# A change to a kernel

A Trainium2 kernel in raw Bass. Each change is traced through the code before it is run; then its result is given, and at the end why.

## The inputs

From the reference program:

~~~python
kernel_name = 'mk_audio_tower_d1_tok_audfeat512_r4_345cf1'
~~~

The reference program's inputs, by name, type and shape:

~~~text
x: float32 [8, 750, 80]
L0_tok_W: float32 [128, 400]
L0_tok_b: float32 [128]
L0_tok_gamma: float32 [128]
L0_tok_beta: float32 [128]
L0_ffn_fc1_w: float32 [512, 128]
L0_ffn_fc1_b: float32 [512]
L0_ffn_fc2_w: float32 [64, 512]
L0_ffn_fc2_b: float32 [64]
~~~

## The kernel

This version passes the check below. Parts that the changes do not touch are left out, as marked.

~~~python
import concourse.bass as bass
from concourse import mybir
from contextlib import ExitStack
FP32 = mybir.dt.float32
F32R = mybir.dt.float32r
FP16 = mybir.dt.float16
ALU = mybir.AluOpType
ACT = mybir.ActivationFunctionType
B, L, D = 8, 750, 80
TAPS = 5
C = 128
HID = 512
T = L - (TAPS - 1)
NP = T // 2
P = 128
EPS = 1e-5
NB = -(-NP // P)
NT = 2 * NB
ROWS = [min(P, NP - P * j) for j in range(NB)]
NPE = NP + 1
TPAD = NP + P * NB
ZW = 2 * NPE + P
PF = 2 * D
PB = PF - P
SPAN = 3
NPX = L // 2
XROWS = [min(P, NPX - P * j) for j in range(NB)]
XW = P + SPAN * PB
WPAD = D + P + SPAN * PF
X_DMAS = 5
KC = HID // P
CH = C // 2
RSQRT_STEPS = 11
LN_STEPS = 5 + RSQRT_STEPS
WARM_START = 9
SHIFT = -64.0
def tower_kernel(nc, x, tok_w, tok_b, tok_gamma, tok_beta, fc1_w, fc1_b, fc2_w, fc2_b, consts, out):
    ctx = ExitStack()
    with ctx:
        def sb(name, shape, dt=FP32):
            return ctx.enter_context(nc.sbuf_tensor(name, shape, dt))
        def ps(name, shape, dt=FP32):
            return ctx.enter_context(nc.psum_tensor(name, shape, dt))
        def sem(name):
            return ctx.enter_context(nc.semaphore(name))
# ... lines 46 to 48 left out
        ident = sb("ident", [P, P])[:, :]
        ident16 = sb("ident16", [P, P], FP16)
# ... lines 51 to 53 left out
        gamma_c = sb("gamma_c", [P, 1])
        beta_c = sb("beta_c", [P, 1])
# ... lines 56 to 59 left out
        shift_c = sb("shift_c", [P, 1])
# ... lines 61 to 63 left out
        fc1_hi = sb("fc1_hi", [P, HID], F32R)
        fc1_lo = sb("fc1_lo", [P, HID], F32R)
        fc2_hl = sb("fc2_hl", [P, KC, 2, CH], F32R)
        xin = [sb(f"xin{u}", [P, NB, XW]) for u in range(2)]
        xa_hi = [sb(f"xa_hi{u}", [P, NPX + 1], F32R) for u in range(2)]
        xa_lo = [sb(f"xa_lo{u}", [P, NPX + 1], F32R) for u in range(2)]
        xb_hi = [sb(f"xb_hi{u}", [SPAN * PB, NPE], F32R) for u in range(2)]
        xb_lo = [sb(f"xb_lo{u}", [SPAN * PB, NPE], F32R) for u in range(2)]
        y = sb("y", [C, (B - 1) * T + TPAD])
        bn = sb("bn", [C, 2 * B, 6])
        bn_mv = sb("bn_mv", [C, 2])
        bn_var = sb("bn_var", [C, 1])
        bn_y = sb("bn_y", [C, 8])
        bn_off = sb("bn_off", [C, 1])
        bn_scale = sb("bn_scale", [C, 1])
        bn_shift = sb("bn_shift", [C, 1])
        h_ch = sb("h_ch", [C, TPAD])
        h = [sb(f"h{u}", [P, NT, C]) for u in range(2)]
        z = [sb(f"z{u}", [P, NT, C + 1]) for u in range(2)]
        z_hi = sb("z_hi", [P, NT, C], FP16)
        z_lo = sb("z_lo", [P, NT, C], FP16)
        zt_hi = sb("zt_hi", [C, ZW], FP16)
        zt_lo = sb("zt_lo", [C, ZW], FP16)
# ... lines 87 to 90 left out
        ln = sb("ln", [P, 2 * NT, 6])
# ... lines 92 to 95 left out
        ln_mean = sb("ln_mean", [P, 2 * NT])
        ln_y = sb("ln_y", [P, 8, 2 * NT])
        ln_rstd = sb("ln_rstd", [P, 2 * NT])
        ln_off = sb("ln_off", [P, NT])
# ... lines 100 to 105 left out
        g_hi = [sb(f"g_hi{u}", [P, KC, NPE], F32R) for u in range(2)]
        g_lo = [sb(f"g_lo{u}", [P, KC, NPE], F32R) for u in range(2)]
        u_sb = [sb(f"u_sb{u}", [P, NB * P]) for u in range(2)]
        o = [sb(f"o{u}", [P, NB, 2, C]) for u in range(2)]
        bank03 = ps("bank03", [P, 4, 512])
        bank45 = ps("bank45", [P, 2, 512])
        bank67 = ps("bank67", [P, 2, 512])
        wt_ps = bank03[:, 0:2, :].rearrange("p a (g c) -> p a g c", c=C)
        fc1t_ps, fold_ps = bank03[:, 2, :], bank03[:, 3, :]
        fc2t_ps = bank03[:, 0, 0:KC * CH]
        xa_ps, xb_ps = bank67[:, 0, 0:NPX], bank67[0:SPAN * PB, 1, 0:NP]
        y_ps = bank45
        s_ps = bank03.rearrange("p (u a) n -> p u a n", u=2)
        o_ps = bank45
        h_ps = bank67.rearrange("p a n -> p (a n)")[:, 0:NT * C].rearrange("p (t c) -> p t c", c=C)
        zt_ps = bank67.bitcast(FP16)
        ll_ps = bank67[:, 0, 0:NPE]
        f_ps = bank03
        u_ps = bank67
        d_ps = bank45
# ... lines 126 to 131 left out
        col_in = sem("col_in")
# ... lines 133 to 136 left out
        ident16_ok = sem("ident16_ok")
        wb_ok = sem("wb_ok")
        wt_tr = sem("wt_tr")
        w_hi_ok, w_lo_ok = sem("w_hi_ok"), sem("w_lo_ok")
        x_tr = sem("x_tr")
        x_hi_ok, x_lo_ok = sem("x_hi_ok"), sem("x_lo_ok")
        xb_hi0_ok = sem("xb_hi0_ok")
        y_mm = sem("y_mm")
        y_ok = sem("y_ok")
        y_st = sem("y_st")
        bn_step = sem("bn_step")
        bn_ok = sem("bn_ok")
        fct_tr = sem("fct_tr")
        fct_ok = sem("fct_ok")
        table_ok = sem("table_ok")
        fold_mm = sem("fold_mm")
        fold_ok = sem("fold_ok")
        h_ch_ok = sem("h_ch_ok")
        h_tr = sem("h_tr")
        h_ok = sem("h_ok")
        st2_ok = sem("st2_ok")
        off_ok = sem("off_ok")
        ln_step = sem("ln_step")
        z_ok, z_hi_ok, z_lo_ok = sem("z_ok"), sem("z_hi_ok"), sem("z_lo_ok")
        z_tr = sem("z_tr")
        zt_hi_ok, zt_lo_ok = sem("zt_hi_ok"), sem("zt_lo_ok")
# ... lines 163 to 169 left out
        ll_t_ok = sem("ll_t_ok")
# ... lines 171 to 178 left out
        FULL = P * (NB - 1)
        def tile_cols(i):
            return (i // NB) * NP + (i % NB) * P
# ... lines 182 to 228 left out
        def _(pool):
# ... lines 230 to 241 left out
            pool.memset(u_sb[0][:, NPE:], 0.0)
            pool.memset(u_sb[1][:, NPE:], 0.0).then_inc(r_ok, 1)
            for u in range(2):
                pool.memset(z[u][:, :, C:C + 1], 1.0).then_inc(cleared, 1)
            def residual(b):
                pool.wait_ge(n_ok, b + 1)
                pool.tensor_tensor(r[:, b, :, :].rearrange("p t c -> p (t c)"),
                                   h2[:, :, :].rearrange("p t c -> p (t c)"),
                                   n[:, :, :].rearrange("p t c -> p (t c)"), ALU.add).then_inc(r_ok, 1)
            with pool.Fori(0, B - 1) as b:
                residual(b)
# ... lines 253 to 268 left out
        def _(pe):
            def keep_warm(products):
                for _ in range(products):
                    nc.tensor.matmul(warm_ps, warm[:, 0:P], warm[:, :], start=True, stop=True)
            def transpose_w(par):
                off = D * (1 - par)
                for s in range(SPAN):
                    nc.tensor.transpose(wt_ps[:, par, s, :], wpad[:, off + PF * s:off + PF * s + P], ident)
                if par == 0:
                    pe.wait_ge(wb_ok, 1)
                nc.tensor.transpose(wt_ps[0:SPAN * PB, par, SPAN, :],
                                    wb[:, par, :, :].rearrange("p s n -> p (s n)"), ident).then_inc(wt_tr, 1)
            def transpose_x(b, u, turn):
                pe.wait_ge(x_in[u], 16 * X_DMAS * (turn + 1))
                if not (isinstance(b, int) and b == 0):
                    pe.wait_ge(x_lo_ok, b)
                for j in range(NB):
                    nc.tensor.transpose(xa_ps[:, P * j:P * j + XROWS[j]], xin[u][0:XROWS[j], j, 0:P],
                                        ident[0:XROWS[j], 0:XROWS[j]])
                for j in range(NB):
                    last = nc.tensor.transpose(xb_ps[:, P * j:P * j + ROWS[j]], xin[u][0:ROWS[j], j, P:XW],
                                               ident[0:ROWS[j], 0:ROWS[j]])
                last.then_inc(x_tr, 1)
            def context_products(b, u):
                for par in range(2):
                    if not (isinstance(b, int) and b == 0):
                        pe.wait_ge(y_ok, 2 * b - 1 + par)
                    k = 0
                    for w, (xa, xb), ready in ((w_hi, (xa_hi, xb_hi), x_hi_ok), (w_hi, (xa_lo, xb_lo), x_lo_ok),
                                               (w_lo, (xa_hi, xb_hi), None)):
                        if par == 0 and ready is not None:
                            pe.wait_ge(ready, b + 1)
                        if ready is None and isinstance(b, int) and b == 0:
                            pe.wait_ge(w_lo_ok, par + 1)
                        for s in range(SPAN + 1):
                            if s < SPAN:
                                lhs, rhs = w[:, par, s, :], xa[u][:, s:s + NPE]
                            else:
                                lhs, rhs = w[0:SPAN * PB, par, s, :], xb[u][:, :]
                            last = nc.tensor.matmul(y_ps[:, par, 0:NPE], lhs, rhs,
                                                    start=(k == 0), stop=(k == 3 * (SPAN + 1) - 1))
                            k += 1
                    last.then_inc(y_mm, 1)
                    if par == 0 and isinstance(b, int) and b == 0:
                        transpose_x(1, 1, 0)
                        pe.wait_ge(w_hi_ok, 2)
# ... lines 315 to 318 left out
            pe.wait_ge(cleared, 2)
            transpose_w(0)
            transpose_x(0, 0, 0)
            transpose_w(1)
            pe.wait_ge(w_hi_ok, 1)
            pe.wait_ge(xb_hi0_ok, 1)
            pe.wait_ge(cleared, 4)
            context_products(0, 0)
            with pe.Fori(0, B // 2 - 1) as i:
# ... lines 328 to 340 left out
            last.then_inc(fct_tr, 1)
            pe.wait_ge(fct_ok, 1)
            nc.tensor.matmul(fold_ps, interp2, fc1_t[:, :], start=True, stop=True).then_inc(fold_mm, 1)
            def transpose_h(b):
                pe.wait_ge(h_ch_ok, b + 1)
                if isinstance(b, int) and b == 0:
                    pe.wait_ge(x_lo_ok, B)
                else:
                    pe.wait_ge(zt_hi_ok, b)
                    pe.wait_ge(zt_lo_ok, b)
                    if not (isinstance(b, int) and b == 1):
                        pe.wait_ge(ll_t_ok, b - 1)
                for i in range(NT):
                    at = tile_cols(i)
                    last = nc.tensor.transpose(h_ps[:, i, :], h_ch[:, at:at + P], ident)
                last.then_inc(h_tr, 1)
            def transpose_z(b):
                pe.wait_ge(z_hi_ok, b + 1)
                for part, zs in enumerate((z_hi, z_lo)):
                    if part:
                        pe.wait_ge(z_lo_ok, b + 1)
                    for i in range(NT):
                        par, j = i // NB, i % NB
                        rows = min(P, NPE - P * j)
                        at = par * NPE + P * j
                        last = nc.tensor.transpose(zt_ps[:, part, at:at + rows], zs[0:rows, i, :],
                                                   ident16[0:rows, 0:rows])
                    last.then_inc(z_tr, 1)
            def transpose_ll(b, dst):
                pe.wait_ge(ll_lo_ok, b + 1)
                for j in range(NB):
                    rows = min(P, NPE - P * j)
                    last = nc.tensor.transpose(dst[:, P * j:P * j + rows],
                                               ll_hl[0:rows, j, :, :].rearrange("p a c -> p (a c)").bitcast(FP32),
                                               ident[0:rows, 0:rows])
                last.then_inc(ll_tr, 1)
# ... lines 377 to 387 left out
            def attend(b, zu, i):
                par, j = i // NB, i % NB
                if j == 0:
                    if isinstance(b, int) and b == 0:
                        pe.wait_ge(y_ok, 2 * B)
                    else:
                        pe.wait_ge(h2_ok, 2 * b - 1 + par)
                for k in range(NT):
                    if i == 0:
                        pe.wait_ge(e_ok, NT * b + k + 1)
                    rows = ROWS[k % NB]
                    last = nc.tensor.matmul(o_ps[:, par, j * (C + 1):(j + 1) * (C + 1)],
                                            e[0:rows, k, tile_cols(i):tile_cols(i) + P],
                                            z[zu][0:rows, k, :], start=(k == 0), stop=(k == NT - 1))
                if j == NB - 1:
                    last.then_inc(o_mm, 1)
            def hidden(b):
                pe.wait_ge(ll_t_ok, b + 2)
                for k in range(KC):
                    if isinstance(b, int) and b == 0:
                        pe.wait_ge(e_ok, B * NT)
                    else:
                        pe.wait_ge(g_ok, KC * b - (KC - 1) + k)
                    rhs = ll_t[:, b, :]
                    nc.tensor.matmul(f_ps[:, k, 0:NPE], fc1_hi[:, P * k:P * k + P], rhs, start=True, stop=False)
                    nc.tensor.matmul(f_ps[:, k, 0:NPE], fc1_lo[:, P * k:P * k + P], rhs, start=False, stop=True)\
                      .then_inc(f_mm, 1)
            def attention(b, u, first=False, last=False):
                pe.wait_ge(zt_hi_ok, b + 1)
                pe.wait_ge(zt_lo_ok, b + 1)
                scores(b, 0)
                scores(b, 1)
                if not last:
                    transpose_h(b + 1)
                for i in range(2, NT):
                    scores(b, i)
                attend(b, u, 0)
                attend(b, u, 1)
                if last:
                    hidden(0)
                attend(b, u, 2)
                attend(b, u, 3)
                if last:
                    hidden(1)
                else:
                    pe.wait_ge(h_ok, b + 2)
                    transpose_z(b + 1)
                attend(b, u, 4)
                if not first:
                    if not last:
                        pe.wait_ge(zt_hi_ok, b + 2)
                    transpose_ll(b - 1, ll_ps)
                attend(b, u, 5)
            pe.wait_ge(ident16_ok, 1)
            transpose_h(0)
            pe.wait_ge(h_ok, 1)
            transpose_z(0)
            pe.wait_ge(fold_ok, 1)
            attention(0, 0, first=True)
            with pe.Fori(0, B // 2 - 1) as i:
                attention(2 * i + 1, 1)
# ... lines 449 to 498 left out
        def _(act):
            act.dma_start(ident, consts[:, 2 * P:3 * P]).then_inc(ident_in, 16)
            act.dma_start(wpad[:, D:D + TAPS * D], tok_w).then_inc(w_in, 16)
            act.wait_ge(cleared, 1)
            nc.scalar.activation(bn_off[:, :], shift_c[:, :], ACT.Exp).then_inc(table_ok, 1)
            nc.scalar.activation(ln_off[:, 0:1], shift_c[:, :], ACT.Copy).then_inc(ll_t_ok, 1)
            def weights_hi(par):
                act.wait_ge(wt_tr, par + 1)
                nc.scalar.activation(w_hi[:, par, 0:SPAN, :], wt_ps[:, par, 0:SPAN, :], ACT.Copy)
                nc.scalar.activation(w_hi[0:SPAN * PB, par, SPAN, :], wt_ps[0:SPAN * PB, par, SPAN, :], ACT.Copy)\
                  .then_inc(w_hi_ok, 1)
            def frames_hi(b, u):
                act.wait_ge(x_tr, b + 1)
                if not (isinstance(b, int) and b < 2):
                    act.wait_ge(y_mm, 2 * b - 2)
                last = nc.scalar.activation(xa_hi[u][:, 0:NPX], xa_ps, ACT.Copy)
                if not (isinstance(b, int) and b == 0):
                    last = nc.scalar.activation(xb_hi[u][:, 0:NP], xb_ps, ACT.Copy)
                last.then_inc(x_hi_ok, 1)
            def relu(b):
                for par in range(2):
                    act.wait_ge(y_mm, 2 * b + par + 1)
                    nc.scalar.activation(y[:, bass.ds(b * T + par * NP, NP)], y_ps[:, par, 0:NP], ACT.Relu,
                                         bias=bias_c[:, :]).then_inc(y_ok, 1)
            weights_hi(0)
            frames_hi(0, 0)
# ... lines 525 to 533 left out
            relu(B - 1)
            nc.scalar.activation(ident16[:, :], ident, ACT.Copy).then_inc(ident16_ok, 1)
            act.wait_ge(col_in, 16 * (3 + KC))
            act.wait_ge(fct_tr, 1)
            nc.scalar.activation(fc1_t[:, :], fc1t_ps, ACT.Copy).then_inc(fct_ok, 1)
            nc.scalar.activation(fc2_hl[:, :, 0, :], fc2t_ps.rearrange("p (k c) -> p k c", c=CH), ACT.Copy)\
              .then_inc(fct_ok, 1)
            act.wait_ge(fold_mm, 1)
            nc.scalar.activation(fc1_hi[:, :], fold_ps, ACT.Copy).then_inc(fct_ok, 1)
            def normalise_channels(b):
                if isinstance(b, int) and b == 0:
                    act.wait_ge(bn_ok, 2)
                else:
                    act.wait_ge(h_tr, b)
                nc.scalar.activation(h_ch[:, :], y[:, bass.ds(b * T, TPAD)], ACT.Identity,
                                     bias=bn_shift[:, :], scale=bn_scale[:, :]).then_inc(h_ch_ok, 1)
            def copy_h(b, u):
                act.wait_ge(h_tr, b + 1)
                if not (isinstance(b, int) and b < 2):
                    act.wait_ge(h2_ok, 2 * b - 2)
                nc.scalar.activation(h[u][:, :, :], h_ps, ACT.Copy).then_inc(h_ok, 1)
            def exponentials(b, i):
                act.wait_ge(s_mm, NT * b + i + 1)
                if i == 0 and not (isinstance(b, int) and b == 0):
                    act.wait_ge(o_mm, 2 * b)
                nc.scalar.activation(e[:, i, 0:T].rearrange("p (a n) -> p a n", a=2), s_ps[:, i % 2, :, 0:NP],
                                     ACT.Exp, bias=shift_c[:, :]).then_inc(e_ok, 1)
            def copy_zt_hi(b):
                act.wait_ge(z_tr, 2 * b + 1)
                if not (isinstance(b, int) and b == 0):
                    act.wait_ge(s_mm, NT * b)
                nc.scalar.activation(zt_hi[:, 0:2 * NPE], zt_ps[:, 0, 0:2 * NPE], ACT.Copy).then_inc(zt_hi_ok, 1)
# ... lines 566 to 572 left out
            def copy_ll(b, src):
                act.wait_ge(ll_tr, b + 2)
                nc.scalar.activation(ll_t[:, b, :], src, ACT.Copy).then_inc(ll_t_ok, 1)
            def attention(b, u, first=False, last=False):
                exponentials(b, 0)
                exponentials(b, 1)
                if not last:
                    copy_h(b + 1, 1 - u)
                for i in range(2, NT):
                    exponentials(b, i)
                if not last and not (isinstance(b, int) and b == B - 2):
                    normalise_channels(b + 2)
                if not first:
                    second_norm(b - 1)
                if not last:
                    copy_zt_hi(b + 1)
                if last:
                    gelu(0, 0)
                    gelu(1, 1)
                if not first:
                    copy_ll(b - 1, ll_ps)
            def gelu(b, u):
                for k in range(KC):
# ... lines 596 to 603 left out
                    if k > 0:
                        act.wait_ge(g_ok, KC * b + k)
                        nc.scalar.activation(g_hi[u][:, k - 1, :], g[u][:, k - 1, :], ACT.Copy)\
                          .then_inc(g_hi_act, 1)
            normalise_channels(0)
            copy_h(0, 0)
            normalise_channels(1)
            copy_zt_hi(0)
            attention(0, 0, first=True)
            with act.Fori(0, B // 2 - 2) as i:
                attention(2 * i + 1, 1)
# ... lines 615 to 626 left out
        def _(dve):
# ... lines 628 to 634 left out
                    wb[:, par, :, :], wpad[:, at:at + SPAN * PF].rearrange("p (s n) -> p s n", n=PF)[:, :, 0:PB])
            last.then_inc(wb_ok, 1)
            def frames_lo(b, u):
                dve.wait_ge(x_hi_ok, b + 1)
                nc.vector.tensor_tensor(xa_lo[u][:, 0:NPX], xa_ps, xa_hi[u][:, 0:NPX].bitcast(FP32), ALU.subtract)
                nc.vector.tensor_tensor(xb_lo[u][:, 0:NP], xb_ps, xb_hi[u][:, 0:NP].bitcast(FP32), ALU.subtract)\
                  .then_inc(x_lo_ok, 1)
            def channel_stats(b):
                for par in range(2):
                    dve.wait_ge(y_ok, 2 * b + par + 1)
                    nc.vector.bn_stats(bn[:, bass.ds(2 * b + par, 1), :].rearrange("p a s -> p (a s)"),
                                       y[:, bass.ds(b * T + par * NP, NP)]).then_inc(y_st, 1)
            def weights_lo(par):
                dve.wait_ge(w_hi_ok, par + 1)
                nc.vector.tensor_tensor(w_lo[:, par, 0:SPAN, :], wt_ps[:, par, 0:SPAN, :],
                                        w_hi[:, par, 0:SPAN, :].bitcast(FP32), ALU.subtract)
                nc.vector.tensor_tensor(w_lo[0:SPAN * PB, par, SPAN, :], wt_ps[0:SPAN * PB, par, SPAN, :],
                                        w_hi[0:SPAN * PB, par, SPAN, :].bitcast(FP32), ALU.subtract)\
                  .then_inc(w_lo_ok, 1)
            dve.wait_ge(x_tr, 1)
            nc.vector.tensor_copy(xb_hi[0][:, 0:NP], xb_ps).then_inc(xb_hi0_ok, 1)
            dve.wait_ge(xb_hi0_ok, 1)
            frames_lo(0, 0)
            weights_lo(0)
            weights_lo(1)
# ... lines 660 to 664 left out
                frames_lo(2 * i + 3, 1)
                channel_stats(2 * i + 2)
            channel_stats(B - 1)
            def rsqrt(out, v, y, scale, done, at):
                def link(instruction):
                    nonlocal at
                    at = at + 1
                    instruction.then_inc(done, 1)
                    dve.wait_ge(done, at)
                I32 = mybir.dt.int32
                link(nc.vector.tensor_scalar(y[0].bitcast(I32), v.bitcast(I32), 1, None, ALU.logical_shift_right))
                link(nc.vector.tensor_scalar(y[1].bitcast(I32), y[0].bitcast(I32), -1.0, float(0x5F3759DF),
                                             ALU.mult, ALU.add))
                for k, s in ((1, 1.0), (3, 1.0), (5, scale)):
                    dst = out if k == 5 else y[k + 2]
                    link(nc.vector.tensor_tensor(y[0], y[k], y[k], ALU.mult))
                    link(nc.vector.scalar_tensor_tensor(y[k + 1], y[0], -0.5 * s, v, ALU.mult, ALU.mult))
                    link(nc.vector.scalar_tensor_tensor(dst, y[k + 1], 1.5 * s, y[k], ALU.add, ALU.mult))
            dve.wait_ge(y_st, 2 * B)
            dve.wait_ge(col_in, 16 * (3 + KC))
            nc.vector.bn_aggr(bn_mv[:, :], bn[:, :, :].rearrange("p a s -> p (a s)")).then_inc(bn_step, 1)
            dve.wait_ge(bn_step, 1)
            nc.vector.tensor_scalar_add(bn_var[:, :], bn_mv[:, 1:2], EPS).then_inc(bn_step, 1)
            dve.wait_ge(bn_step, 2)
            rsqrt(bn_y[:, 7:8], bn_var[:, :], [bn_y[:, k:k + 1] for k in range(7)], 1.0, bn_step, 2)
            nc.vector.tensor_tensor(bn_scale[:, :], bn_y[:, 7:8], gamma_c[:, :], ALU.mult).then_inc(bn_ok, 1)
            dve.wait_ge(bn_ok, 1)
            dve.wait_ge(table_ok, 1)
            nc.vector.tensor_tensor(bn_off[:, :], bn_mv[:, 0:1], bn_scale[:, :], ALU.mult)\
              .then_inc(bn_step, 1)
            dve.wait_ge(bn_step, 2 + RSQRT_STEPS + 1)
            nc.vector.tensor_tensor(bn_shift[:, :], beta_c[:, :], bn_off[:, :], ALU.subtract)\
              .then_inc(bn_ok, 1)
            def feed_forward_lows():
                dve.wait_ge(fct_ok, 3)
                nc.vector.tensor_tensor(fc2_hl[:, :, 1, :], fc2t_ps.rearrange("p (k c) -> p k c", c=CH),
                                        fc2_hl[:, :, 0, :].bitcast(FP32), ALU.subtract)
                nc.vector.tensor_tensor(fc1_lo[:, :], fold_ps, fc1_hi[:, :].bitcast(FP32), ALU.subtract)\
                  .then_inc(fold_ok, 1)
            def add_attention(b, u):
                for par in range(2):
                    dve.wait_ge(o_mm, 2 * b + par + 1)
# ... lines 707 to 720 left out
            def first_stats(b, u):
                dve.wait_ge(h_ok, b + 1)
                for i in range(NT):
                    last = nc.vector.bn_stats(ln[:, NT + i, :], h[u][:, i, :])
                last.then_inc(st2_ok, 1)
            def layer_norms(lo, hi, turn, stats):
                at = LN_STEPS * turn
                dve.wait_ge(st2_ok, stats)
                nc.vector.tensor_tensor(ln_dif[:, lo:hi], ln[:, lo:hi, 1], ln[:, lo:hi, 4], ALU.subtract)\
                  .then_inc(ln_step, 1)
                nc.vector.tensor_tensor(ln_sum[:, lo:hi, :], ln[:, lo:hi, 1:3], ln[:, lo:hi, 4:6], ALU.add)\
                  .then_inc(ln_step, 1)
                dve.wait_ge(ln_step, at + 1)
                nc.vector.scalar_tensor_tensor(ln_sq[:, lo:hi], ln_dif[:, lo:hi], C / 4.0, ln_dif[:, lo:hi],
                                               ALU.mult, ALU.mult).then_inc(ln_step, 1)
                dve.wait_ge(ln_step, at + 3)
                nc.vector.scalar_tensor_tensor(ln_var[:, lo:hi], ln_sq[:, lo:hi], C * EPS, ln_sum[:, lo:hi, 1],
                                               ALU.add, ALU.add).then_inc(ln_step, 1)
                nc.vector.tensor_scalar(ln_mean[:, lo:hi], ln_sum[:, lo:hi, 0], 0.5, None, ALU.mult)\
                  .then_inc(ln_step, 1)
                dve.wait_ge(ln_step, at + 5)
                rsqrt(ln_rstd[:, lo:hi], ln_var[:, lo:hi], [ln_y[:, k, lo:hi] for k in range(7)],
                      float(C) ** 0.5, ln_step, at + 5)
            def second_offsets():
                nc.vector.scalar_tensor_tensor(ln_off[:, :], ln_mean[:, 0:NT], -1.0, ln_rstd[:, 0:NT],
                                               ALU.mult, ALU.mult).then_inc(off_ok, 1)
            def band(b):
                dve.wait_ge(n_ok, b + 1)
                nc.vector.tensor_tensor(q[:, :, :], n[:, 0:NB, :], n[:, NB:NT, :], ALU.add).then_inc(q_ok, 1)
                dve.wait_ge(q_ok, b + 1)
                qv = q[:, :, :].rearrange("p j (c two) -> p j c two", two=2)
                nc.vector.tensor_tensor(ll2[:, :, :], qv[:, :, :, 0], qv[:, :, :, 1], ALU.add).then_inc(ll2_ok, 1)
                dve.wait_ge(ll2_ok, b + 1)
                dve.wait_ge(ll_tr, b + 1)
                nc.vector.tensor_scalar(ll_hl[:, :, 0, :], ll2[:, :, :], 0.5, None, ALU.mult).then_inc(ll_hi_ok, 1)
                dve.wait_ge(ll_hi_ok, b + 1)
                nc.vector.scalar_tensor_tensor(ll_hl[:, :, 1, :], ll2[:, :, :], 0.5,
                                               ll_hl[:, :, 0, :].bitcast(FP32), ALU.mult, ALU.subtract)\
                  .then_inc(ll_lo_ok, 1)
            def first_norm(b, u):
                if not (isinstance(b, int) and b < 2):
                    dve.wait_ge(o_mm, 2 * b - 2)
                for i in range(NT):
                    last = nc.vector.tensor_scalar(z[u][:, i, 0:C], h[u][:, i, :], ln_mean[:, NT + i:NT + i + 1],
                                                   ln_rstd[:, NT + i:NT + i + 1], ALU.subtract, ALU.mult)
                last.then_inc(z_ok, 1)
                dve.wait_ge(z_ok, b + 1)
                if not (isinstance(b, int) and b == 0):
                    dve.wait_ge(z_tr, 2 * b)
                nc.vector.tensor_copy(z_hi[:, :, :], z[u][:, :, 0:C]).then_inc(z_hi_ok, 1)
                dve.wait_ge(z_hi_ok, b + 1)
                nc.vector.tensor_tensor(z_lo[:, :, :], z[u][:, :, 0:C], z_hi[:, :, :], ALU.subtract)\
                  .then_inc(z_lo_ok, 1)
            def copy_zt_lo(b):
                if not (isinstance(b, int) and b == 0):
                    dve.wait_ge(s_mm, NT * b)
                dve.wait_ge(z_tr, 2 * b + 2)
                nc.vector.tensor_copy(zt_lo[:, 0:2 * NPE], zt_ps[:, 1, 0:2 * NPE]).then_inc(zt_lo_ok, 1)
            def attention(b, u, first=False, last=False):
                if not first:
                    add_attention(b - 1, 1 - u)
                if not last:
                    first_stats(b + 1, 1 - u)
                layer_norms(NT if first else 0, NT if last else 2 * NT, b + 1, 2 * b + 2 if not last else 2 * B - 1)
                if not first:
                    second_offsets()
                if not last:
                    first_norm(b + 1, 1 - u)
                if not first:
                    band(b - 1)
                if not last:
                    copy_zt_lo(b + 1)
            feed_forward_lows()
            first_stats(0, 0)
            layer_norms(NT, 2 * NT, 0, 1)
            first_norm(0, 0)
            copy_zt_lo(0)
            attention(0, 0, first=True)
            with dve.Fori(0, B // 2 - 1) as i:
                attention(2 * i + 1, 1)
# ... lines 801 to 853 left out
_INS = ['x', 'L0_tok_W', 'L0_tok_b', 'L0_tok_gamma', 'L0_tok_beta', 'L0_ffn_fc1_w', 'L0_ffn_fc1_b',
# ... lines 855 to 866 left out
def kernel(**inputs):
# ... lines 868 to 876 left out
    for name, a in arrays.items():
        args.append(nc.dram_tensor(name, a.shape, _mybir.dt.from_np(a.dtype), kind="ExternalInput").ap())
    args.append(nc.dram_tensor("out", (B, T, C), _mybir.dt.float32, kind="ExternalOutput").ap())
# ... lines 880 to 883 left out
~~~

## The check

Each version is built for the chip and then run in the instruction-level simulator with its race detector on. The run must end, and the outputs must be finite and agree with the reference within bounds. A version can fail by a data race, a semaphore race, a deadlock, NaN or inf, wrong values, a read of memory that it has not written, or a refusal by the build. The simulator fills memory that was never written with NaN and refuses most reads of bytes that still belong to an earlier tile. The race detector takes semaphore waits and drains, with what follows from them, as order. Queue order serves between TensorE's matmuls and transposes, except in the row-tile case below; on another engine it does not order a compute instruction's write after an earlier compute instruction's read, whatever the distance. It also counts as data races, when nothing orders them, two engines on one PSUM bank and 32-partition quadrant, reads included; two matmuls from different row tiles of one tiling mode into one bank and quadrant; and two Pool instructions in which different Q7 cores both read or both write the same 16 partitions, the cores being counted from each operand's start partition. A wait on an engine's compute instruction covers its earlier compute instructions. Most reads of SBUF or PSUM bytes last written under another tensor's name are refused, padding included.

## Change 1, to the kernel above

~~~diff
--- before.py
+++ after.py
@@ -30,9 +30,10 @@
 X_DMAS = 5
 KC = HID // P
 CH = C // 2
-RSQRT_STEPS = 11
+RSQRT_STEPS = 10
 LN_STEPS = 5 + RSQRT_STEPS
 WARM_START = 9
+WARM_NORM, WARM_Z = 12, 18
 SHIFT = -64.0
 def tower_kernel(nc, x, tok_w, tok_b, tok_gamma, tok_beta, fc1_w, fc1_b, fc2_w, fc2_b, consts, out):
     ctx = ExitStack()
@@ -74,7 +75,8 @@
         bn_mv = sb("bn_mv", [C, 2])
         bn_var = sb("bn_var", [C, 1])
         bn_y = sb("bn_y", [C, 8])
-        bn_off = sb("bn_off", [C, 1])
+        bn_half = sb("bn_half", [C, 1])
+        bn_mean_neg = sb("bn_mean_neg", [C, 1])
         bn_scale = sb("bn_scale", [C, 1])
         bn_shift = sb("bn_shift", [C, 1])
         h_ch = sb("h_ch", [C, TPAD])
@@ -106,6 +108,8 @@
         g_hi = [sb(f"g_hi{u}", [P, KC, NPE], F32R) for u in range(2)]
         g_lo = [sb(f"g_lo{u}", [P, KC, NPE], F32R) for u in range(2)]
         u_sb = [sb(f"u_sb{u}", [P, NB * P]) for u in range(2)]
+        fc2_raw = g[0][:, 0, 0:KC * CH]
+        fc1_raw = g[0][:, 1:3, :].rearrange("p k n -> p (k n)")[:, 0:HID]
         o = [sb(f"o{u}", [P, NB, 2, C]) for u in range(2)]
         bank03 = ps("bank03", [P, 4, 512])
         bank45 = ps("bank45", [P, 2, 512])
@@ -119,6 +123,9 @@
         o_ps = bank45
         h_ps = bank67.rearrange("p a n -> p (a n)")[:, 0:NT * C].rearrange("p (t c) -> p t c", c=C)
         zt_ps = bank67.bitcast(FP16)
+        h0_ps = bank67[:, :, 0:NB * C].rearrange("p a (j c) -> p a j c", c=C)
+        zt0_ps = [[bank67[:, par, :].bitcast(FP16)[:, 0:NPE] for par in range(2)],
+                  [bank03[:, 2 + par, :].bitcast(FP16)[:, 0:NPE] for par in range(2)]]
         ll_ps = bank67[:, 0, 0:NPE]
         f_ps = bank03
         u_ps = bank67
@@ -140,7 +147,7 @@
         w_hi_ok, w_lo_ok = sem("w_hi_ok"), sem("w_lo_ok")
         x_tr = sem("x_tr")
         x_hi_ok, x_lo_ok = sem("x_hi_ok"), sem("x_lo_ok")
-        xb_hi0_ok = sem("xb_hi0_ok")
+        xa0_tr, xa0_hi_ok = sem("xa0_tr"), sem("xa0_hi_ok")
         y_mm = sem("y_mm")
         y_ok = sem("y_ok")
         y_st = sem("y_st")
@@ -150,10 +157,15 @@
         fct_ok = sem("fct_ok")
         table_ok = sem("table_ok")
         fold_mm = sem("fold_mm")
+        folded_ok = sem("folded_ok")
         fold_ok = sem("fold_ok")
         h_ch_ok = sem("h_ch_ok")
         h_tr = sem("h_tr")
         h_ok = sem("h_ok")
+        h_ch_odd_ok, h_even_tr = sem("h_ch_odd_ok"), sem("h_even_tr")
+        st_even_ok = sem("st_even_ok")
+        off0_ok, z_odd_ok, z_hi_odd_ok = sem("off0_ok"), sem("z_odd_ok"), sem("z_hi_odd_ok")
+        z_lo_even_ok, z_even_tr = sem("z_lo_even_ok"), sem("z_even_tr")
         st2_ok = sem("st2_ok")
         off_ok = sem("off_ok")
         ln_step = sem("ln_step")
@@ -243,6 +255,11 @@
             pool.memset(u_sb[1][:, NPE:], 0.0).then_inc(r_ok, 1)
             for u in range(2):
                 pool.memset(z[u][:, :, C:C + 1], 1.0).then_inc(cleared, 1)
+            pool.wait_ge(folded_ok, 1)
+            pool.tensor_tensor(fc2_hl[:, :, 1, :], fc2_raw.rearrange("p (k c) -> p k c", c=CH),
+                               fc2_hl[:, :, 0, :].bitcast(FP32), ALU.subtract)
+            pool.tensor_tensor(fc1_lo[:, :], fc1_raw, fc1_hi[:, :].bitcast(FP32), ALU.subtract)\
+                .then_inc(fold_ok, 1)
             def residual(b):
                 pool.wait_ge(n_ok, b + 1)
                 pool.tensor_tensor(r[:, b, :, :].rearrange("p t c -> p (t c)"),
@@ -283,8 +300,10 @@
                 if not (isinstance(b, int) and b == 0):
                     pe.wait_ge(x_lo_ok, b)
                 for j in range(NB):
-                    nc.tensor.transpose(xa_ps[:, P * j:P * j + XROWS[j]], xin[u][0:XROWS[j], j, 0:P],
-                                        ident[0:XROWS[j], 0:XROWS[j]])
+                    last = nc.tensor.transpose(xa_ps[:, P * j:P * j + XROWS[j]], xin[u][0:XROWS[j], j, 0:P],
+                                               ident[0:XROWS[j], 0:XROWS[j]])
+                if isinstance(b, int) and b == 0:
+                    last.then_inc(xa0_tr, 1)
                 for j in range(NB):
                     last = nc.tensor.transpose(xb_ps[:, P * j:P * j + ROWS[j]], xin[u][0:ROWS[j], j, P:XW],
                                                ident[0:ROWS[j], 0:ROWS[j]])
@@ -296,7 +315,8 @@
                     k = 0
                     for w, (xa, xb), ready in ((w_hi, (xa_hi, xb_hi), x_hi_ok), (w_hi, (xa_lo, xb_lo), x_lo_ok),
                                                (w_lo, (xa_hi, xb_hi), None)):
-                        if par == 0 and ready is not None:
+                        first = isinstance(b, int) and b == 0 and par == 0 and k == 0
+                        if par == 0 and ready is not None and not first:
                             pe.wait_ge(ready, b + 1)
                         if ready is None and isinstance(b, int) and b == 0:
                             pe.wait_ge(w_lo_ok, par + 1)
@@ -304,10 +324,14 @@
                             if s < SPAN:
                                 lhs, rhs = w[:, par, s, :], xa[u][:, s:s + NPE]
                             else:
+                                if first:
+                                    pe.wait_ge(x_hi_ok, 1)
                                 lhs, rhs = w[0:SPAN * PB, par, s, :], xb[u][:, :]
                             last = nc.tensor.matmul(y_ps[:, par, 0:NPE], lhs, rhs,
                                                     start=(k == 0), stop=(k == 3 * (SPAN + 1) - 1))
                             k += 1
+                        if first:
+                            transpose_w(1)
                     last.then_inc(y_mm, 1)
                     if par == 0 and isinstance(b, int) and b == 0:
                         transpose_x(1, 1, 0)
@@ -319,9 +343,8 @@
             pe.wait_ge(cleared, 2)
             transpose_w(0)
             transpose_x(0, 0, 0)
-            transpose_w(1)
             pe.wait_ge(w_hi_ok, 1)
-            pe.wait_ge(xb_hi0_ok, 1)
+            pe.wait_ge(xa0_hi_ok, 1)
             pe.wait_ge(cleared, 4)
             context_products(0, 0)
             with pe.Fori(0, B // 2 - 1) as i:
@@ -341,15 +364,41 @@
             last.then_inc(fct_tr, 1)
             pe.wait_ge(fct_ok, 1)
             nc.tensor.matmul(fold_ps, interp2, fc1_t[:, :], start=True, stop=True).then_inc(fold_mm, 1)
+            def start_attention():
+                pe.wait_ge(y_ok, 2 * B)
+                keep_warm(WARM_NORM)
+                pe.wait_ge(x_lo_ok, B)
+                for par in range(2):
+                    if par == 0:
+                        pe.wait_ge(h_ch_ok, 1)
+                    else:
+                        pe.wait_ge(h_ch_odd_ok, 1)
+                    for j in range(NB):
+                        at = par * NP + P * j
+                        last = nc.tensor.transpose(h0_ps[:, par, j, :], h_ch[:, at:at + P], ident)
+                    last.then_inc(h_even_tr if par == 0 else h_tr, 1)
+                keep_warm(WARM_Z)
+                pe.wait_ge(ident16_ok, 1)
+                pe.wait_ge(h_ok, 1)
+                pe.wait_ge(folded_ok, 1)
+                for part, zs in enumerate((z_hi, z_lo)):
+                    for par in range(2):
+                        if part == 0:
+                            pe.wait_ge(z_hi_ok if par == 0 else z_hi_odd_ok, 1)
+                        else:
+                            pe.wait_ge(z_lo_even_ok if par == 0 else z_lo_ok, 1)
+                        for j in range(NB):
+                            rows = min(P, NPE - P * j)
+                            last = nc.tensor.transpose(zt0_ps[part][par][:, P * j:P * j + rows],
+                                                       zs[0:rows, NB * par + j, :],
+                                                       ident16[0:rows, 0:rows])
+                        last.then_inc(z_even_tr if par == 0 else z_tr, 1)
             def transpose_h(b):
                 pe.wait_ge(h_ch_ok, b + 1)
-                if isinstance(b, int) and b == 0:
-                    pe.wait_ge(x_lo_ok, B)
-                else:
-                    pe.wait_ge(zt_hi_ok, b)
-                    pe.wait_ge(zt_lo_ok, b)
-                    if not (isinstance(b, int) and b == 1):
-                        pe.wait_ge(ll_t_ok, b - 1)
+                pe.wait_ge(zt_hi_ok, b)
+                pe.wait_ge(zt_lo_ok, b)
+                if not (isinstance(b, int) and b == 1):
+                    pe.wait_ge(ll_t_ok, b - 1)
                 for i in range(NT):
                     at = tile_cols(i)
                     last = nc.tensor.transpose(h_ps[:, i, :], h_ch[:, at:at + P], ident)
@@ -424,6 +473,7 @@
                 attend(b, u, 0)
                 attend(b, u, 1)
                 if last:
+                    pe.wait_ge(fold_ok, 1)
                     hidden(0)
                 attend(b, u, 2)
                 attend(b, u, 3)
@@ -438,11 +488,7 @@
                         pe.wait_ge(zt_hi_ok, b + 2)
                     transpose_ll(b - 1, ll_ps)
                 attend(b, u, 5)
-            pe.wait_ge(ident16_ok, 1)
-            transpose_h(0)
-            pe.wait_ge(h_ok, 1)
-            transpose_z(0)
-            pe.wait_ge(fold_ok, 1)
+            start_attention()
             attention(0, 0, first=True)
             with pe.Fori(0, B // 2 - 1) as i:
                 attention(2 * i + 1, 1)
@@ -500,7 +546,7 @@
             act.dma_start(ident, consts[:, 2 * P:3 * P]).then_inc(ident_in, 16)
             act.dma_start(wpad[:, D:D + TAPS * D], tok_w).then_inc(w_in, 16)
             act.wait_ge(cleared, 1)
-            nc.scalar.activation(bn_off[:, :], shift_c[:, :], ACT.Exp).then_inc(table_ok, 1)
+            nc.scalar.activation(bn_half[:, :], shift_c[:, :], ACT.Exp).then_inc(table_ok, 1)
             nc.scalar.activation(ln_off[:, 0:1], shift_c[:, :], ACT.Copy).then_inc(ll_t_ok, 1)
             def weights_hi(par):
                 act.wait_ge(wt_tr, par + 1)
@@ -508,13 +554,16 @@
                 nc.scalar.activation(w_hi[0:SPAN * PB, par, SPAN, :], wt_ps[0:SPAN * PB, par, SPAN, :], ACT.Copy)\
                   .then_inc(w_hi_ok, 1)
             def frames_hi(b, u):
-                act.wait_ge(x_tr, b + 1)
-                if not (isinstance(b, int) and b < 2):
-                    act.wait_ge(y_mm, 2 * b - 2)
-                last = nc.scalar.activation(xa_hi[u][:, 0:NPX], xa_ps, ACT.Copy)
-                if not (isinstance(b, int) and b == 0):
-                    last = nc.scalar.activation(xb_hi[u][:, 0:NP], xb_ps, ACT.Copy)
-                last.then_inc(x_hi_ok, 1)
+                if isinstance(b, int) and b == 0:
+                    act.wait_ge(xa0_tr, 1)
+                    nc.scalar.activation(xa_hi[u][:, 0:NPX], xa_ps, ACT.Copy).then_inc(xa0_hi_ok, 1)
+                    act.wait_ge(x_tr, 1)
+                else:
+                    act.wait_ge(x_tr, b + 1)
+                    if not (isinstance(b, int) and b == 1):
+                        act.wait_ge(y_mm, 2 * b - 2)
+                    nc.scalar.activation(xa_hi[u][:, 0:NPX], xa_ps, ACT.Copy)
+                nc.scalar.activation(xb_hi[u][:, 0:NP], xb_ps, ACT.Copy).then_inc(x_hi_ok, 1)
             def relu(b):
                 for par in range(2):
                     act.wait_ge(y_mm, 2 * b + par + 1)
@@ -536,15 +585,13 @@
             act.wait_ge(col_in, 16 * (3 + KC))
             act.wait_ge(fct_tr, 1)
             nc.scalar.activation(fc1_t[:, :], fc1t_ps, ACT.Copy).then_inc(fct_ok, 1)
-            nc.scalar.activation(fc2_hl[:, :, 0, :], fc2t_ps.rearrange("p (k c) -> p k c", c=CH), ACT.Copy)\
-              .then_inc(fct_ok, 1)
+            nc.scalar.activation(fc2_hl[:, :, 0, :], fc2t_ps.rearrange("p (k c) -> p k c", c=CH), ACT.Copy)
+            nc.scalar.activation(fc2_raw, fc2t_ps, ACT.Copy)
             act.wait_ge(fold_mm, 1)
-            nc.scalar.activation(fc1_hi[:, :], fold_ps, ACT.Copy).then_inc(fct_ok, 1)
+            nc.scalar.activation(fc1_hi[:, :], fold_ps, ACT.Copy)
+            nc.scalar.activation(fc1_raw, fold_ps, ACT.Copy).then_inc(folded_ok, 1)
             def normalise_channels(b):
-                if isinstance(b, int) and b == 0:
-                    act.wait_ge(bn_ok, 2)
-                else:
-                    act.wait_ge(h_tr, b)
+                act.wait_ge(h_tr, b)
                 nc.scalar.activation(h_ch[:, :], y[:, bass.ds(b * T, TPAD)], ACT.Identity,
                                      bias=bn_shift[:, :], scale=bn_scale[:, :]).then_inc(h_ch_ok, 1)
             def copy_h(b, u):
@@ -605,10 +652,31 @@
                         act.wait_ge(g_ok, KC * b + k)
                         nc.scalar.activation(g_hi[u][:, k - 1, :], g[u][:, k - 1, :], ACT.Copy)\
                           .then_inc(g_hi_act, 1)
-            normalise_channels(0)
-            copy_h(0, 0)
-            normalise_channels(1)
-            copy_zt_hi(0)
+            def start_attention():
+                act.wait_ge(bn_ok, 2)
+                nc.scalar.activation(h_ch[:, 0:NB * P], y[:, 0:NB * P], ACT.Identity,
+                                     bias=bn_shift[:, :], scale=bn_scale[:, :]).then_inc(h_ch_ok, 1)
+                for par in range(2):
+                    if par == 0:
+                        act.wait_ge(st_even_ok, 1)
+                    else:
+                        act.wait_ge(st2_ok, 1)
+                    last = nc.scalar.activation(h[0][:, NB * par:NB * par + NB, :], h0_ps[:, par, :, :], ACT.Copy)
+                last.then_inc(h_ok, 1)
+                normalise_channels(1)
+                act.wait_ge(h_ok, 1)
+                act.wait_ge(off0_ok, 1)
+                for i in range(NB, NT):
+                    last = nc.scalar.activation(z[0][:, i, 0:C], h[0][:, i, :], ACT.Identity,
+                                                bias=ln_off[:, i:i + 1], scale=ln_rstd[:, NT + i:NT + i + 1])
+                last.then_inc(z_odd_ok, 1)
+                act.wait_ge(z_odd_ok, 1)
+                nc.scalar.activation(z_hi[:, NB:NT, :], z[0][:, NB:NT, 0:C], ACT.Copy).then_inc(z_hi_odd_ok, 1)
+                act.wait_ge(z_even_tr, 1)
+                nc.scalar.activation(zt_hi[:, 0:NPE], zt0_ps[0][0], ACT.Copy)
+                act.wait_ge(z_tr, 1)
+                nc.scalar.activation(zt_hi[:, NPE:2 * NPE], zt0_ps[0][1], ACT.Copy).then_inc(zt_hi_ok, 1)
+            start_attention()
             attention(0, 0, first=True)
             with act.Fori(0, B // 2 - 2) as i:
                 attention(2 * i + 1, 1)
@@ -635,8 +703,13 @@
                     wb[:, par, :, :], wpad[:, at:at + SPAN * PF].rearrange("p (s n) -> p s n", n=PF)[:, :, 0:PB])
             last.then_inc(wb_ok, 1)
             def frames_lo(b, u):
-                dve.wait_ge(x_hi_ok, b + 1)
+                if isinstance(b, int) and b == 0:
+                    dve.wait_ge(xa0_hi_ok, 1)
+                else:
+                    dve.wait_ge(x_hi_ok, b + 1)
                 nc.vector.tensor_tensor(xa_lo[u][:, 0:NPX], xa_ps, xa_hi[u][:, 0:NPX].bitcast(FP32), ALU.subtract)
+                if isinstance(b, int) and b == 0:
+                    dve.wait_ge(x_hi_ok, 1)
                 nc.vector.tensor_tensor(xb_lo[u][:, 0:NP], xb_ps, xb_hi[u][:, 0:NP].bitcast(FP32), ALU.subtract)\
                   .then_inc(x_lo_ok, 1)
             def channel_stats(b):
@@ -651,9 +724,6 @@
                 nc.vector.tensor_tensor(w_lo[0:SPAN * PB, par, SPAN, :], wt_ps[0:SPAN * PB, par, SPAN, :],
                                         w_hi[0:SPAN * PB, par, SPAN, :].bitcast(FP32), ALU.subtract)\
                   .then_inc(w_lo_ok, 1)
-            dve.wait_ge(x_tr, 1)
-            nc.vector.tensor_copy(xb_hi[0][:, 0:NP], xb_ps).then_inc(xb_hi0_ok, 1)
-            dve.wait_ge(xb_hi0_ok, 1)
             frames_lo(0, 0)
             weights_lo(0)
             weights_lo(1)
@@ -665,42 +735,53 @@
                 frames_lo(2 * i + 3, 1)
                 channel_stats(2 * i + 2)
             channel_stats(B - 1)
+            I32 = mybir.dt.int32
+            at = 0
+            def link(instruction):
+                nonlocal at
+                at = at + 1
+                instruction.then_inc(bn_step, 1)
+                dve.wait_ge(bn_step, at)
+            dve.wait_ge(y_st, 2 * B)
+            dve.wait_ge(table_ok, 1)
+            dve.wait_ge(col_in, 16 * (3 + KC))
+            mean, var = bn_mv[:, 0:1], bn_mv[:, 1:2]
+            yk = [bn_y[:, k:k + 1] for k in range(8)]
+            link(nc.vector.bn_aggr(bn_mv[:, :], bn[:, :, :].rearrange("p a s -> p (a s)")))
+            link(nc.vector.tensor_scalar(bn_var[:, :], var, EPS, None, ALU.add))
+            link(nc.vector.tensor_scalar(yk[7].bitcast(I32), bn_var[:, :].bitcast(I32), 1, None,
+                                         ALU.logical_shift_right))
+            nc.vector.tensor_scalar(bn_half[:, :], bn_var[:, :], -0.5, None, ALU.mult)
+            nc.vector.tensor_scalar(bn_mean_neg[:, :], mean, -1.0, None, ALU.mult)
+            link(nc.vector.tensor_scalar(yk[0].bitcast(I32), yk[7].bitcast(I32), -1.0, float(0x5F3759DF),
+                                         ALU.mult, ALU.add))
+            for k in (0, 2):
+                link(nc.vector.tensor_scalar(yk[k + 1], yk[k], bn_half[:, :], yk[k], ALU.mult, ALU.mult))
+                link(nc.vector.scalar_tensor_tensor(yk[k + 2], yk[k + 1], 1.5, yk[k], ALU.add, ALU.mult))
+            nc.vector.tensor_scalar(yk[5], yk[4], bn_half[:, :], yk[4], ALU.mult, ALU.mult)
+            link(nc.vector.tensor_tensor(yk[6], yk[4], gamma_c[:, :], ALU.mult))
+            nc.vector.scalar_tensor_tensor(bn_scale[:, :], yk[5], 1.5, yk[6], ALU.add, ALU.mult).then_inc(bn_ok, 1)
+            dve.wait_ge(bn_ok, 1)
+            nc.vector.tensor_scalar(bn_shift[:, :], bn_scale[:, :], bn_mean_neg[:, :], beta_c[:, :],
+                                    ALU.mult, ALU.add).then_inc(bn_ok, 1)
             def rsqrt(out, v, y, scale, done, at):
                 def link(instruction):
                     nonlocal at
                     at = at + 1
                     instruction.then_inc(done, 1)
                     dve.wait_ge(done, at)
-                I32 = mybir.dt.int32
+                A1, B1 = 0.703952253, 0.703952253 * 2.38924456
                 link(nc.vector.tensor_scalar(y[0].bitcast(I32), v.bitcast(I32), 1, None, ALU.logical_shift_right))
-                link(nc.vector.tensor_scalar(y[1].bitcast(I32), y[0].bitcast(I32), -1.0, float(0x5F3759DF),
+                link(nc.vector.tensor_scalar(y[1].bitcast(I32), y[0].bitcast(I32), -1.0, float(0x5F1FFFF9),
                                              ALU.mult, ALU.add))
-                for k, s in ((1, 1.0), (3, 1.0), (5, scale)):
-                    dst = out if k == 5 else y[k + 2]
-                    link(nc.vector.tensor_tensor(y[0], y[k], y[k], ALU.mult))
-                    link(nc.vector.scalar_tensor_tensor(y[k + 1], y[0], -0.5 * s, v, ALU.mult, ALU.mult))
-                    link(nc.vector.scalar_tensor_tensor(dst, y[k + 1], 1.5 * s, y[k], ALU.add, ALU.mult))
-            dve.wait_ge(y_st, 2 * B)
-            dve.wait_ge(col_in, 16 * (3 + KC))
-            nc.vector.bn_aggr(bn_mv[:, :], bn[:, :, :].rearrange("p a s -> p (a s)")).then_inc(bn_step, 1)
-            dve.wait_ge(bn_step, 1)
-            nc.vector.tensor_scalar_add(bn_var[:, :], bn_mv[:, 1:2], EPS).then_inc(bn_step, 1)
-            dve.wait_ge(bn_step, 2)
-            rsqrt(bn_y[:, 7:8], bn_var[:, :], [bn_y[:, k:k + 1] for k in range(7)], 1.0, bn_step, 2)
-            nc.vector.tensor_tensor(bn_scale[:, :], bn_y[:, 7:8], gamma_c[:, :], ALU.mult).then_inc(bn_ok, 1)
-            dve.wait_ge(bn_ok, 1)
-            dve.wait_ge(table_ok, 1)
-            nc.vector.tensor_tensor(bn_off[:, :], bn_mv[:, 0:1], bn_scale[:, :], ALU.mult)\
-              .then_inc(bn_step, 1)
-            dve.wait_ge(bn_step, 2 + RSQRT_STEPS + 1)
-            nc.vector.tensor_tensor(bn_shift[:, :], beta_c[:, :], bn_off[:, :], ALU.subtract)\
-              .then_inc(bn_ok, 1)
-            def feed_forward_lows():
-                dve.wait_ge(fct_ok, 3)
-                nc.vector.tensor_tensor(fc2_hl[:, :, 1, :], fc2t_ps.rearrange("p (k c) -> p k c", c=CH),
-                                        fc2_hl[:, :, 0, :].bitcast(FP32), ALU.subtract)
-                nc.vector.tensor_tensor(fc1_lo[:, :], fold_ps, fc1_hi[:, :].bitcast(FP32), ALU.subtract)\
-                  .then_inc(fold_ok, 1)
+                link(nc.vector.tensor_tensor(y[0], y[1], y[1], ALU.mult))
+                link(nc.vector.scalar_tensor_tensor(y[2], y[0], -A1, v, ALU.mult, ALU.mult))
+                link(nc.vector.scalar_tensor_tensor(y[3], y[2], B1, y[1], ALU.add, ALU.mult))
+                link(nc.vector.tensor_tensor(y[0], y[3], y[3], ALU.mult))
+                link(nc.vector.tensor_tensor(y[4], y[0], v, ALU.mult))
+                link(nc.vector.tensor_scalar(y[5], y[4], 0.375 * scale, -1.25 * scale, ALU.mult, ALU.add))
+                link(nc.vector.tensor_tensor(y[6], y[5], y[4], ALU.mult))
+                link(nc.vector.scalar_tensor_tensor(out, y[6], 1.875 * scale, y[3], ALU.add, ALU.mult))
             def add_attention(b, u):
                 for par in range(2):
                     dve.wait_ge(o_mm, 2 * b + par + 1)
@@ -790,11 +871,36 @@
                     band(b - 1)
                 if not last:
                     copy_zt_lo(b + 1)
-            feed_forward_lows()
-            first_stats(0, 0)
-            layer_norms(NT, 2 * NT, 0, 1)
-            first_norm(0, 0)
-            copy_zt_lo(0)
+            def start_attention():
+                nc.vector.tensor_scalar(h_ch[:, NB * P:], y[:, NB * P:TPAD], bn_scale[:, :], bn_shift[:, :],
+                                        ALU.mult, ALU.add).then_inc(h_ch_odd_ok, 1)
+                for par in range(2):
+                    dve.wait_ge(h_even_tr if par == 0 else h_tr, 1)
+                    for j in range(NB):
+                        last = nc.vector.bn_stats(ln[:, NT + NB * par + j, :], h0_ps[:, par, j, :])
+                    last.then_inc(st_even_ok if par == 0 else st2_ok, 1)
+                layer_norms(NT, 2 * NT, 0, 1)
+                nc.vector.scalar_tensor_tensor(ln_off[:, :], ln_mean[:, NT:], -1.0, ln_rstd[:, NT:],
+                                               ALU.mult, ALU.mult).then_inc(off0_ok, 1)
+                dve.wait_ge(h_ok, 1)
+                for i in range(NB):
+                    last = nc.vector.tensor_scalar(z[0][:, i, 0:C], h[0][:, i, :], ln_mean[:, NT + i:NT + i + 1],
+                                                   ln_rstd[:, NT + i:NT + i + 1], ALU.subtract, ALU.mult)
+                last.then_inc(z_ok, 1)
+                dve.wait_ge(z_ok, 1)
+                nc.vector.tensor_copy(z_hi[:, 0:NB, :], z[0][:, 0:NB, 0:C]).then_inc(z_hi_ok, 1)
+                dve.wait_ge(z_hi_ok, 1)
+                nc.vector.tensor_tensor(z_lo[:, 0:NB, :], z[0][:, 0:NB, 0:C], z_hi[:, 0:NB, :], ALU.subtract)\
+                  .then_inc(z_lo_even_ok, 1)
+                dve.wait_ge(z_hi_odd_ok, 1)
+                nc.vector.tensor_tensor(z_lo[:, NB:NT, :], z[0][:, NB:NT, 0:C], z_hi[:, NB:NT, :], ALU.subtract)\
+                  .then_inc(z_lo_ok, 1)
+                dve.wait_ge(z_even_tr, 2)
+                nc.vector.tensor_copy(zt_lo[:, 0:NPE], zt0_ps[1][0])
+                dve.wait_ge(z_tr, 2)
+                nc.vector.tensor_copy(zt_lo[:, NPE:2 * NPE], zt0_ps[1][1]).then_inc(zt_lo_ok, 1)
+            dve.wait_ge(bn_ok, 2)
+            start_attention()
             attention(0, 0, first=True)
             with dve.Fori(0, B // 2 - 1) as i:
                 attention(2 * i + 1, 1)
~~~

### Trace

1. The hunks in order.
 - Constants: `RSQRT_STEPS` 11→10, so `LN_STEPS` 16→15; `WARM_NORM, WARM_Z` added.
 - SBUF: `bn_off` replaced by `bn_half` and `bn_mean_neg`; `fc2_raw`, `fc1_raw` are views of `g[0]`.
 - PSUM views: `h0_ps` (banks 6, 7), `zt0_ps` (6, 7 for hi; 2, 3 for lo).
 - Semaphores: `xa0_tr`, `xa0_hi_ok`, `folded_ok`, and the even/odd start set.
 - Pool: takes the two feed-forward subtracts.
 - PE: `xa0_tr`, a later `transpose_w(1)`, `start_attention`, a shorter `transpose_h`, `fold_ok` before `hidden(0)`.
 - ACT: two-part `frames_hi`, raw copies, `start_attention`.
 - DVE: two-part `frames_lo`, inline batch-norm chain, new `rsqrt`, `start_attention`.

2. Sizes: T=746, NP=373, NB=3, NT=6, NPE=374, NPX=375, TPAD=757. Each `h0_ps` half is 384 fp32, within a 512-column bank. Each `zt0_ps` piece is 374 fp16 = 748 bytes, within 2 KiB. Its parts start at 0, 128, 256 with 128, 128, 118 elements: all even, as the Trainium skill's PSUM page requires for paired 2-byte transposes. SBUF grows by a few bytes.

3. Start of the frames. PE writes xa (bank 6), raises `xa0_tr`, then writes xb (bank 7) while ACT reads bank 6. DVE reads bank 6 only after `dve.wait_ge(xa0_hi_ok, 1)`, when ACT has left it, and bank 7 after `x_hi_ok`. `transpose_x(1, 1, 0)` overwrites both after `x_lo_ok` ≥ 1, which is on DVE's last read. ACT's reads precede that through `x_hi_ok`. `xb_hi[0]` is now written by ACT, and PE takes it after `pe.wait_ge(x_hi_ok, 1)`. Closed.

4. Does the moved `transpose_w(1)` deadlock? It follows the first four products, which need `w_hi_ok` 1, `xa0_hi_ok` and `x_hi_ok` 1. ACT issues `weights_hi(0)` and `frames_hi(0, 0)` first, and neither needs `wt_tr` 2. Later par 0 needs `x_lo_ok` 1 and `w_lo_ok` 1, which DVE gives before `weights_lo(1)` waits for `w_hi_ok` 2. The ACT place of `weights_hi(1)` is partly left out, but it comes after `frames_hi(0, 0)`, and either order against `frames_hi(1, 1)` is free of a cycle. The transposes write bank 1, while the open sum is in bank 4, so its has_written bits stay. `first` is true only while k==0 at the start of a weight pass, so the call is made once.

5. Batch norm. `link` counts from 0: aggr 1, var 2, shift 3, magic 4, then 5 to 8, then yk[6] 9. `bn_half` and `bn_mean_neg` have no own increment, but the wait for 4 on a later DVE instruction covers them. yk[5] is covered by the wait for 9. ACT's Exp write of `bn_half` is ordered by `table_ok`. Algebra: each step is y(1.5 − 0.5vy²), three in all, and the last multiplies by gamma. `bn_shift` = scale·(−mean)+beta. `gamma_c` and `beta_c` have `col_in`. Correct.

6. New `rsqrt`: links are shift, magic, square, two stt, square, mult, scalar, mult, stt = 10, which matches `RSQRT_STEPS`; turn t starts at 15t. The first step gives y1·A1(2.38924456 − v·y1²); the second gives y3(1.875 − 1.25t + 0.375t²) with t = v·y3², scaled. The constant rounds in fp32 by 7 integer steps, which is negligible. First-step error near 1e-3 becomes about 1e-9 after the cubic step. Every read is behind a wait.

7. Feed-forward lows. ACT copies banks 0 and 3 into `g[0]`, then raises `folded_ok`. Pool waits for it and reads SBUF only, so no PSUM operand reaches Pool. All starts are partition 0, so each core keeps its own partitions. `fct_ok` now reaches 1, and PE waits for 1; the removed wait for 3 has no printed survivor. When are `fc1_lo` and `fc2_hl` read? `hidden(0)` follows `pe.wait_ge(fold_ok, 1)`. Does gelu overwrite `g[0]` under Pool's read? Its printed part does not show the head; g comes from `f_ps`, whose products follow `fold_ok`. The definition of `g` is left out; use as `g[u][:, k - 1, :]` beside `g_hi` fits 374 columns, and 2·374 ≥ 512.

8. `h_ch` at the start: ACT writes 0:384, DVE 384:757. PE even reads 0:384 after `h_ch_ok`; odd reads 373:757 after `h_ch_odd_ok` too. `normalise_channels(1)` overwrites all after `h_tr` 1, which follows both writes through PE. `y` columns 0:757 lie in batches 0 and 1, whose `y_ok` DVE took.

9. Banks 6 and 7 for h: PE enters after `x_lo_ok` 8. DVE reads bank 6 while PE writes 7; ACT reads 6 after `st_even_ok`, 7 after `st2_ok`. PE returns for z after `h_ok`, which lies behind both. Banks 2 and 3 are entered after `folded_ok`, the last ACT reads of `fc1t_ps` and `fold_ps`. Closed.

10. `keep_warm` writes `warm_ps`, whose bank is left out. The wait `y_ok` 16 before it frees banks 4 and 5; a placement elsewhere would matter in step 9, but no printed line says so.

11. z for batch 0. DVE writes even tiles after `h_ok`, ACT odd tiles after its own `h_ok` wait and `off0_ok`, which covers `ln_rstd`. `ln_off[:, i]` is −mean·rstd of column NT+i. ACT splits odd after `z_odd_ok`; DVE forms odd low after `z_hi_odd_ok`. That wait also precedes DVE's rewrite of `ln_rstd` in `attention(0)`. Is ACT's early write to `ln_off` ordered? Later ACT `y_ok` waits on DVE cover it.

12. Transposes of z: `z_even_tr` 1, `z_tr` 1, `z_even_tr` 2, `z_tr` 2. ACT reads bank 6 while PE is in 7, then 7 after `z_tr` 1; DVE reads 2 while PE is in 3, then 3 after `z_tr` 2. `scores` comes after `zt_hi_ok` and `zt_lo_ok` 1, so banks 2 and 3 are free. Handover: `z_tr`=2, and `first_norm(1, 1)` waits for 2, `copy_zt_hi(1)` for 3, `copy_zt_lo(1)` for 4. `z_ok`, `z_hi_ok`, `z_lo_ok`, `st2_ok`, `h_tr`, `h_ok` are 1; `h_ch_ok` becomes 2. All match the loops.

13. Cycle test at the start: ACT h → PE even → DVE stats → ACT copy → DVE and ACT norm → PE z → copies. `normalise_channels(1)` waits only for `h_tr` 1, given earlier. ACT's fold precedes PE's `folded_ok` wait. No cycle.

14. No fault was found. The riskiest new access is the low-half transposes into banks 2 and 3, closed by `pe.wait_ge(folded_ok, 1)`; next is Pool's read of `g[0]`, closed by `fold_ok` before `hidden(0)`. What remains is the unseen bank of `warm_ps`. The forecast is a pass.

Verdict before the run: it passes the check (chance of passing: 83 in 100).

### Result

The version passed the check.

## Why change 1 passed

A near version failed with a data race:

~~~text
RaceCondition: Single-core race (core 0)
READ(h0) without proper synchronization with prior op WRITE(h0) which is Activation instruction #49, but this READ is only synchronized with Activation instructions through #47.
Prior Instruction I-1464 : ACT Activation wait:S[st2_ok]>=1 out=[dt.float32@h0_set+384:[[768, 128], [1, 384]]] in=[dt.float32@bank67_set+512:[[1024, 128], [1, 384]], 0, 1, 0] func=ActivationFunctionType.Copy  update:S[h_ok]++1
[cut]
~~~

From that version to this one:

~~~diff
--- before.py
+++ after.py
@@ -34,5 +34,5 @@
 LN_STEPS = 5 + RSQRT_STEPS
 WARM_START = 9
-WARM_NORM, WARM_Z = 14, 18
+WARM_NORM, WARM_Z = 12, 18
 SHIFT = -64.0
 def tower_kernel(nc, x, tok_w, tok_b, tok_gamma, tok_beta, fc1_w, fc1_b, fc2_w, fc2_b, consts, out):
@@ -665,4 +665,5 @@
                 last.then_inc(h_ok, 1)
                 normalise_channels(1)
+                act.wait_ge(h_ok, 1)
                 act.wait_ge(off0_ok, 1)
                 for i in range(NB, NT):
~~~

The tightest place is ACT's own read of `h[0]` in `start_attention`. ACT writes the odd half from `h0_ps[:, 1]` with `last.then_inc(h_ok, 1)`, issues `normalise_channels(1)`, and then reads `h[0][:, i, :]` for `i` in `range(NB, NT)`. The line that keeps this right is `act.wait_ge(h_ok, 1)`.

The near version lacks that line. Its message names the prior write: the ACT Copy waiting `S[st2_ok]>=1`, writing `h0_set+384` and updating `S[h_ok]++1`. The reader is synchronized with Activation instructions only through #47, while the write is #49. The reading instruction is cut from the message; the added line makes ACT's odd-tile normalisation the likely one. `off0_ok` does not help: DVE raises it before its own `dve.wait_ge(h_ok, 1)`, so its wait carries order only from earlier ACT work. The other differing line, `WARM_NORM` 14 to 12, alters only a count of warming products.

The deciding rule comes from the message, with the check's statement that waits and drains count as order: queue order on ACT does not order a read after a write. The Trainium skill's VectorE page agrees for one measured ScalarE case, an accumulator output read stale as the next `scale`.

The trace in hindsight. Step 11 decided it: "ACT odd tiles after its own `h_ok` wait" is the line the near version lacks. Recounted: ten links in `rsqrt`, nine in the batch norm, and `z_tr` at 2 after the start all hold.

The ranges of step 8 hold too: the odd slices start at 373, 501 and 629, so the reads end at 757, as said.



Steps 4, 7 and 10 rested on left-out lines: the place of `weights_hi(1)`, the head of gelu with the definition of `g`, and the bank of `warm_ps`. The pass settles these three for the simulator; the chip was not run.

To carry over. When work moves onto an engine that itself wrote the operand shortly before, check for a wait that covers that write (one on its own semaphore, or on a later compute instruction's, for instance) or an explicit drain; a wait on another engine's signal raised before that write was observed does not serve.
